# A change to a kernel

A Trainium2 kernel in Tile for eight cores. Each change is traced through the code before it is run; then its result is given, and at the end why.

## The inputs

From the reference program:

~~~python
kernel_name = 'mk_adaln_ffn_d1_seqx_r4_4a0a41'
~~~

The reference program's inputs, by name, type and shape, before any split over the cores:

~~~text
x: bfloat16 [2, 1024, 256]
cond_1024: bfloat16 [2, 256]
L0_cond_Wx: bfloat16 [256, 256]
L0_cond_Wh: bfloat16 [256, 256]
L0_cond_b: bfloat16 [256]
L0_ffn_gate_w: bfloat16 [8, 256]
L0_ffn_wg: bfloat16 [8, 1024, 256]
L0_ffn_wu: bfloat16 [8, 1024, 256]
L0_ffn_wd: bfloat16 [8, 256, 1024]
~~~

## The kernel

This version passes the check below. Parts that the changes do not touch are left out, as marked.

~~~python
import concourse.bass as bass
from concourse import mybir
from concourse.libnrt import (
    PhysicalAddress,
    get_dma_mask_from_physical,
    logical_to_physical_core_id,
)
from concourse.masks import make_identity
BF = mybir.dt.bfloat16
FH = mybir.dt.float16
F32 = mybir.dt.float32
ACT = mybir.ActivationFunctionType
OP = mybir.AluOpType
AX = mybir.AxisListType
L = 4
WARM = 18
STEPS = WARM + L
NG = -(-STEPS // L)
HALO = 32
TT = 128
XC = HALO + TT + L
MAX_DEFECT = 2.0 ** -8
CAP = 96
BIG = 256
NARM = 128
def input_shard_spec():
    return {}
def _peer(arm, rank):
    base = arm.logical - arm.logical % 8
    phys = logical_to_physical_core_id(base + rank, arm.node_id_4, trn_type="TRN2")
    legal = get_dma_mask_from_physical(int(arm) % 128, phys)
    return PhysicalAddress.from_phys(phys, node_id=arm.node_id_4), legal
def _pick(legal, first, n):
    out, k = 0, 0
    engines = [e for e in range(16) if legal >> e & 1]
    for i in range(n):
        out |= 1 << engines[(first + i) % len(engines)]
    return out
def _die_exchange(tc, cc, sem, done, dst, src):
    for arm in tc.SwitchCoreId([mybir.EngineType.Pool], n=NARM):
        me = arm.logical % 8
# ... lines 42 to 55 left out
ROWS = {
# ... lines 57 to 60 left out
}
def _return_rows(tc, cc, sem, done, dst, src, to):
    share = 16 // len(to)
    for arm in tc.SwitchCoreId([mybir.EngineType.Pool], n=NARM):
# ... lines 65 to 83 left out
def _dense_expert(tc, nc, d, er, hTs, wcol, acc, wn, wT, hidd, pa, wk, identb):
    for kind in range(2):
        nc.sync.dma_start(
            out=wn[kind][:], in_=d[kind][bass.ds(er, 1), :, :].rearrange("o (i p) h -> p (o i) h", p=128)
        )
    nc.sync.dma_start(
        out=wn[2][:], in_=d[2][bass.ds(er, 1), :, :].rearrange("o (t p) i -> p (o t) i", p=128)
    )
    for kind in range(3):
        for q in range(2):
            tpw = pa.tile([128, 1024], BF, name="tpwd", tag="A")
            for n in range(8):
                if kind < 2:
                    src_ = wn[kind][:, n, q * 128 : (q + 1) * 128]
                else:
                    it = q * 4 + n // 2
                    src_ = wn[2][:, n % 2, it * 128 : (it + 1) * 128]
                nc.tensor.transpose(tpw[:, n * 128 : (n + 1) * 128], src_, identb[:])
            nc.vector.tensor_copy(wT[kind][:, 0, q, :], tpw[:])
    wdT = wT[2][:, 0].rearrange("p q (i h) -> p (q i) h", h=256)
    for it in range(8):
        ps_ = []
        for kind in range(2):
            p_ = pa.tile([128, 256], F32, name="GU"[kind] + "d", tag="A")
            for k in range(2):
                nc.tensor.matmul(
                    p_[:], lhsT=wT[kind][:, 0, k, it * 128 : (it + 1) * 128], rhs=hTs[:, k, :],
                    start=(k == 0), stop=(k == 1),
                )
            ps_.append(p_)
        sgd = wk.tile([128, 256], BF, name="sgd")
        nc.scalar.activation(sgd[:], ps_[0][:], ACT.Silu)
        nc.vector.tensor_mul(hidd[:, it, :], ps_[1][:], sgd[:])
    for b in range(2):
        yp = pa.tile([128, 256], F32, name="ypd", tag="A")
        for it in range(8):
            nc.tensor.matmul(
                yp[:], lhsT=hidd[:, it, b * 128 : (b + 1) * 128], rhs=wdT[:, it, :],
                start=(it == 0), stop=(it == 7),
            )
        nc.vector.scalar_tensor_tensor(
            acc[:, b, :], yp[:], wcol(b), acc[:, b, :], op0=OP.mult, op1=OP.add
        )
def _exact(tc, nc, sb, pa, pb, wk, t, x, out, d, wn, wT, hidd):
    Wx, Wh, brow, gwT, h0x, identb = t
    Wh32 = sb.tile([128, 2, 256], F32, name="Wh32")
    nc.vector.tensor_copy(Wh32[:], Wh[:])
    hc = sb.tile([128, 2, 2], F32, name="hc")
    nc.vector.tensor_copy(hc[:], h0x[:, :, 1:3])
    io8 = sb.tile([128, 8], mybir.dt.int32, name="io8")
    nc.gpsimd.iota(io8[:], pattern=[[1, 8]], base=0, channel_multiplier=0)
    io8f = sb.tile([128, 8], F32, name="io8f")
    nc.vector.tensor_copy(io8f[:], io8[:])
    orow = sb.tile([1, 256], BF, name="orow")
    nc.vector.memset(orow[:], 1.0)
    xb = sb.tile([128, 2, 256], BF, name="xb")
    xTf = sb.tile([128, 2, 256], BF, name="xTf")
    XW = sb.tile([128, 2, 2, 128], F32, name="XW")
    hTf = sb.tile([128, 2, 2, 128], FH, name="hTf")
    m8f = sb.tile([128, 2, 8], F32, name="m8f")
    lsf = sb.tile([128, 2, 8], F32, name="lsf")
    ix = sb.tile([128, 2, 8], mybir.dt.uint32, name="ix")
    ixf = sb.tile([128, 2, 8], F32, name="ixf")
    pr = sb.tile([128, 2, 3], F32, name="pr")
    cw = sb.tile([128, 2, 8], F32, name="cw")
    one2 = sb.tile([128, 2, 8], F32, name="one2")
    acc = sb.tile([128, 2, 256], F32, name="acc2")
    ob = sb.tile([128, 2, 256], BF, name="ob")
    with tc.For_i(0, 8, 1) as i:
# ... lines 153 to 155 left out
        tp = pb.tile([128, 2, 256], BF, name="tpf", tag="B")
# ... lines 157 to 162 left out
        for m in range(2):
            ms = slice(m * 128, (m + 1) * 128)
            px = pa.tile([128, 256], F32, name="px", tag="A")
# ... lines 166 to 169 left out
        with tc.For_i(0, TT, 1) as tt:
            pz = pa.tile([128, 2, 2], F32, name="pz", tag="A")
# ... lines 172 to 177 left out
            z = wk.tile([128, 2, 2], F32, name="z")
# ... lines 179 to 181 left out
        lgf = pb.tile([128, 2, 8], F32, name="lgf", tag="B")
# ... lines 183 to 215 left out
def kernel(tc, ins, outs):
    nc = tc.nc
    E = mybir.EngineType
    with (
        tc.sbuf_pool(name="sb", bufs=1) as sb,
        tc.sbuf_pool(name="wk", bufs=3) as wk,
        tc.psum_pool(name="pa", bufs=4) as pa,
        tc.psum_pool(name="pb", bufs=4) as pb,
        tc.manual_schedule(engines={E.PE, E.Activation, E.DVE, E.SP}),
    ):
        _body(tc, nc, ins, outs[0], sb, wk, pa, pb)
def _body(tc, nc, ins, out, sb, wk, pa, pb):
    x, cond = ins["x"], ins["cond_1024"]
    Wx_d, Wh_d, b_d = ins["L0_cond_Wx"], ins["L0_cond_Wh"], ins["L0_cond_b"]
# ... lines 230 to 235 left out
    recv = [sb.tile([128, 4, 2, CAP], FH, name=f"recv{e}") for e in range(2)]
    yrecv = [sb.tile([CAP, 4, 256], BF, name=f"yrecv{e}") for e in range(2)]
    obuf = [[sb.tile([128, 2, 256], BF, name=f"obuf{q}{b}") for b in range(2)] for q in range(4)]
    chkb = sb.tile([128, 8, 12], FH, name="chkb")
    xm = sb.tile([128, 2, 256], BF, name="xm")
    xh = sb.tile([HALO, 2, 256], BF, name="xh")
    Wx = sb.tile([128, 2, 256], BF, name="Wx")
    Wh = sb.tile([128, 2, 256], BF, name="Wh")
    pid_s = nc.sync.partition_id()
    pid_a = nc.scalar.partition_id()
    hoff = nc.scalar.snap(((pid_a + 7) & 7) * TT + (TT - HALO))
    nc.scalar.dma_start(
        out=xh[:], in_=x[:, bass.ds(hoff, HALO), :].rearrange("b p d -> p b d")
    )
    nc.sync.dma_start(
        out=xm[:], in_=x[:, bass.ds(pid_s * TT, TT), :].rearrange("b p d -> p b d")
    )
    nc.scalar.dma_start(out=Wx[:], in_=Wx_d.rearrange("(k p) h -> p k h", p=128))
    nc.sync.dma_start(out=Wh[:], in_=Wh_d.rearrange("(k p) h -> p k h", p=128))
    dumb = sb.tile([128, 512], BF, name="dumb")
    nc.vector.memset(dumb[:], 0.0)
    warm = sb.tile([128, 1], F32, name="warm")
    nc.vector.memset(warm[:], 0.0)
    nc.scalar.activation(warm[:], warm[:], ACT.Silu)
    def warm_pe(n):
        dps = pa.tile([128, 512], F32, name="dps", tag="A")
        for i in range(n):
            nc.tensor.matmul(dps[:], lhsT=dumb[:, 0:128], rhs=dumb[:], start=True, stop=True)
    warm_pe(6)
    identb = sb.tile([128, 128], BF, name="identb")
    make_identity(nc, identb[:])
    brow = sb.tile([1, 256], BF, name="brow")
    nc.gpsimd.dma_start(out=brow[:], in_=b_d[None, :])
    small = sb.tile([2, 256], BF, name="small")
    nc.gpsimd.dma_start(out=small[:], in_=cond[:, :])
    gw = sb.tile([8, 256], BF, name="gw")
    nc.gpsimd.dma_start(out=gw[:], in_=gw_d[:, :])
    j_s = nc.sync.snap((pid_s & 3) * 2)
    wn = {}
    for e in range(2):
        for kind, d in ((0, wg_d), (1, wu_d)):
            t = sb.tile([128, 8, 256], BF, name=f"wn{kind}{e}")
# ... lines 278 to 282 left out
        t = sb.tile([128, 2, 1024], BF, name=f"wn2{e}")
# ... lines 284 to 288 left out
    cm = sb.tile([128, 2, 8], F32, name="cm")
# ... lines 290 to 292 left out
    ind = sb.tile([128, 2, XC], BF, name="ind")
    nc.vector.memset(ind[:], 0.0)
    nc.vector.memset(ind[0:1, :, :], 1.0)
    h0x = sb.tile([128, 2, 3], BF, name="h0x")
    nc.vector.memset(h0x[:], 0.0)
    aug = sb.tile([128, 256], BF, name="aug")
    nc.vector.memset(aug[:], 0.0)
    pid_v = nc.vector.partition_id()
    masks = sb.tile([128, 2], F32, name="masks")
# ... lines 302 to 309 left out
    tri = sb.tile([128, 128], BF, name="tri")
    nc.gpsimd.memset(tri[:], 1.0)
    nc.gpsimd.affine_select(
        out=tri[:], in_=tri[:], pattern=[[1, 128]], compare_op=OP.is_gt, fill=0.0,
        base=0, channel_multiplier=-1,
    )
    nc.gpsimd.affine_select(
        out=tri[:], in_=tri[:], pattern=[[1, 128]], compare_op=OP.not_equal, fill=-float(BIG),
        base=0, channel_multiplier=-1,
    )
    ones = sb.tile([128, 128], BF, name="ones")
    nc.gpsimd.memset(ones[:], 1.0)
    nc.gpsimd.memset(chkb[:], 0.0)
    iota_i = sb.tile([128, 4, CAP], mybir.dt.int32, name="iota_i")
    nc.gpsimd.iota(iota_i[:], pattern=[[0, 4], [1, CAP]], base=-BIG, channel_multiplier=0)
    iota1 = sb.tile([128, 4, CAP], BF, name="iota1")
    nc.gpsimd.tensor_copy(iota1[:], iota_i[:])
    for q in range(4):
        for b in range(2):
            nc.gpsimd.memset(obuf[q][b][:], 0.0)
    aps = pb.tile([3, 256], F32, name="aps", tag="B")
    nc.tensor.matmul(aps[:], lhsT=identb[0:1, 0:3], rhs=brow[:], start=True, stop=False)
    tp0 = pb.tile([128, 2, 2], BF, name="tp0", tag="B")
    for k in range(2):
        nc.tensor.transpose(tp0[:, k, :], small[0:2, k * 128 : (k + 1) * 128], identb[0:2, 0:2])
    nc.vector.tensor_copy(h0x[:, :, 1:3], tp0[:])
    xT = sb.tile([128, 2, 2, XC], BF, name="xT")
    nc.gpsimd.memset(xT[:, :, :, HALO + TT :], 0.0)
    tph = pb.tile([128, 2, 2, HALO], BF, name="tph", tag="B")
    for k in range(2):
        for b in range(2):
            nc.tensor.transpose(
                tph[:, k, b, :], xh[:, b, k * 128 : (k + 1) * 128], identb[0:HALO, 0:HALO]
            )
    nc.scalar.activation(xT[:, :, :, 0:HALO], tph[:], ACT.Copy, scale=masks[:, 0:1])
    for k in range(2):
        tp = pb.tile([128, 2, TT], BF, name="tpx", tag="B")
        for b in range(2):
            nc.tensor.transpose(tp[:, b, :], xm[:, b, k * 128 : (k + 1) * 128], identb[:])
        nc.vector.tensor_copy(xT[:, k, :, HALO : HALO + TT], tp[:])
    for k in range(2):
        nc.tensor.matmul(aps[:], lhsT=h0x[:, k, :], rhs=Wh[:, k, :], start=False, stop=(k == 1))
    nc.scalar.copy(aug[0:3, :], aps[:])
    def prefill(g):
        ps = pa.tile([128, 2, 2 * TT], F32, name="ps", tag="A")
        w0 = HALO - WARM + L * g
        jobs = []
        for src_ in (0, 1, 2):
            for m in range(2):
                ms = slice(m * 128, (m + 1) * 128)
                o = ps[:, m, :].rearrange("p (b t) -> p b t", b=2)
                if src_ < 2:
                    lhsT, rhs = Wx[:, src_, ms], xT[:, src_, :, w0 : w0 + TT]
                else:
                    lhsT, rhs = aug[:, ms], ind[:, :, w0 : w0 + TT]
                def job(o=o, lhsT=lhsT, rhs=rhs, first=(src_ == 0 and m == 0)):
                    nc.tensor.matmul(o, lhsT=lhsT, rhs=rhs, start=first, stop=False, skip_group_check=True)
                jobs.append(job)
        return ps, jobs
    ps, jobs = prefill(0)
    for jb in jobs[:4]:
        jb()
    for jb in jobs[4:]:
        jb()
    gwT = sb.tile([128, 2, 8], BF, name="gwT")
    tpg = pb.tile([128, 2, 8], BF, name="tpg", tag="B")
    for k in range(2):
        nc.tensor.transpose(tpg[:, k, :], gw[:, k * 128 : (k + 1) * 128], identb[0:8, 0:8])
    nc.vector.tensor_copy(gwT[:], tpg[:])
    identh = sb.tile([128, 128], FH, name="identh")
    nc.vector.tensor_copy(identh[:], identb[:])
    wT = [sb.tile([128, 2, 2, 1024], BF, name=f"wT{kind}") for kind in range(3)]
    wdT = wT[2][:].rearrange("p e q (i h) -> p e (q i) h", h=256)
    def wprep():
        for e in range(2):
            for kind in range(3):
                for q in range(2):
                    tpw = pb.tile([128, 1024], BF, name="tpw", tag="B")
                    for n in range(8):
                        if kind < 2:
                            src_ = wn[kind, e][:, n, q * 128 : (q + 1) * 128]
                        else:
                            it = q * 4 + n // 2
                            src_ = wn[2, e][:, n % 2, it * 128 : (it + 1) * 128]
                        nc.tensor.transpose(tpw[:, n * 128 : (n + 1) * 128], src_, identb[:])
                        if n == 7 and (e, kind, q) == (1, 2, 1):
                            nc.scalar.copy(wT[kind][:, e, q, :], tpw[:])
                        elif n == 7:
                            nc.vector.tensor_copy(wT[kind][:, e, q, :], tpw[:])
                        yield
    wp = wprep()
    hT = sb.tile([128, 2, 2 * TT], FH, name="hT")
    hw = sb.tile([128, 2, 64], FH, name="hw")
    hs = None
    nxt = None
    for n in range(STEPS):
        g, s = divmod(n, L)
        pv = ps[:].rearrange("p m (c s) -> p m c s", s=L)[:, :, :, s]
        if hs is not None:
            for m in range(2):
                for k in range(2):
                    nc.tensor.matmul(
                        pv[:, m, :], lhsT=Wh[:, k, m * 128 : (m + 1) * 128],
                        rhs=hs[:, k, :], start=False, stop=(k == 1),
                        skip_group_check=True,
                    )
        if n == WARM - 1:
            hs = hw[:]
        elif n < WARM:
            ht = wk.tile([128, 2, 64], FH, name="ht")
            hs = ht[:]
        else:
            hs = hT[:].rearrange("p m (c s) -> p m c s", s=L)[:, :, :, n - WARM]
        nc.scalar.activation(hs, pv, ACT.Tanh)
        if g + 1 < NG:
            if s == 0:
                nxt, jobs = prefill(g + 1)
            for jb in jobs[2 * s : 2 * s + 2]:
                jb()
        if 0 < n < STEPS - 1:
            for _ in range(7 if s == L - 1 or g == NG - 1 else 3 + s // 2):
                next(wp, None)
        if s == L - 1:
            ps = nxt
    lg = pb.tile([128, 2, 8], F32, name="lg", tag="B")
    for b in range(2):
        for k in range(2):
            nc.tensor.matmul(
                lg[:, b, :], lhsT=hT[:, k, b * TT : (b + 1) * TT], rhs=gwT[:, k, :],
                start=(b == 0 and k == 0), stop=(k == 1), skip_group_check=True,
            )
    th = pb.tile([128, 2, 256], FH, name="th", tag="B")
    for b in range(2):
        for k in range(2):
            nc.tensor.transpose(
                th[:, b, k * 128 : (k + 1) * 128], hT[:, k, b * TT : (b + 1) * TT], identh[:]
            )
    m8 = sb.tile([128, 2, 8], F32, name="m8")
    for b in range(2):
        nc.vector.max(m8[:, b, :], lg[:, b, :])
    sel = sb.tile([128, 2, 8], BF, name="sel")
    nc.vector.tensor_tensor(
        sel[:], lg[:], m8[:, :, 1:2].to_broadcast([128, 2, 8]), op=OP.is_ge
    )
    cnt = pb.tile([128, 2, 8], F32, name="cnt", tag="B")
    nc.tensor.matmul(cnt[:, 0, :], lhsT=tri[:], rhs=sel[:, 0, :], start=True, stop=True, skip_group_check=True)
    nc.tensor.matmul(cnt[:, 1, :], lhsT=tri[:], rhs=sel[:, 1, :], start=False, stop=False, skip_group_check=True)
    nc.tensor.matmul(cnt[:, 1, :], lhsT=ones[:], rhs=sel[:, 0, :], start=False, stop=True, skip_group_check=True)
    htok = sb.tile([128, 2, 256], FH, name="htok")
    nc.scalar.copy(htok[:], th[:])
    for _ in wp:
        pass
    tot = pb.tile([128, 8], F32, name="tot", tag="B")
    for b in range(2):
        nc.tensor.matmul(tot[:], lhsT=ones[:], rhs=sel[:, b, :], start=(b == 0), stop=(b == 1))
    P = [sb.tile([128, 2, 4, CAP], BF, name=f"P{par}") for par in range(2)]
    disp = [sb.tile([128, 4, 2, CAP], FH, name=f"disp{par}") for par in range(2)]
    def one_hot(par, b):
        nc.vector.tensor_tensor(
            P[par][:, b],
            iota1[:],
            cnt[:, b, :].rearrange("p (j e) -> p j e", e=2)[:, :, par : par + 1].to_broadcast([128, 4, CAP]),
            op=OP.is_equal,
        )
    def dispatch(par):
        dps_ = [pa.tile([128, 4, CAP], F32, name="dp", tag="A") for k in range(2)]
        for b in range(2):
            for k in range(2):
                nc.tensor.matmul(
                    dps_[k][:].rearrange("p e s -> p (e s)"),
                    lhsT=htok[:, b, k * 128 : (k + 1) * 128],
                    rhs=P[par][:, b].rearrange("p e s -> p (e s)"),
                    start=(b == 0), stop=(b == 1),
                )
        nc.scalar.copy(disp[par][:, :, 0, :], dps_[0][:])
        return lambda: nc.vector.tensor_copy(disp[par][:, :, 1, :], dps_[1][:])
    one_hot(0, 0)
    one_hot(0, 1)
    evac = dispatch(0)
    one_hot(1, 0)
    over = sb.tile([1, 16], mybir.dt.int32, name="over")
    tmax = sb.tile([1, 1], F32, name="tmax")
    nc.vector.tensor_reduce(tmax[:], tot[0:1, :], axis=AX.X, op=OP.max)
    nc.vector.tensor_scalar(over[:, 8:9], tmax[:], float(CAP), None, op0=OP.is_gt)
    evac()
    one_hot(1, 1)
    xr = sb.tile([128, 2, 256], F32, name="xr")
    nc.gpsimd.tensor_copy(xr[:], xm[:])
    dW = (wg_d, wu_d, wd_d)
    wnd = [sb.tile([128, 8, 256], BF, name="wnd0"), sb.tile([128, 8, 256], BF, name="wnd1"),
           sb.tile([128, 2, 1024], BF, name="wnd2")]
    wTd = [sb.tile([128, 1, 2, 1024], BF, name=f"wTd{kind}") for kind in range(3)]
    hidd = sb.tile([128, 8, 256], BF, name="hidd")
    any_over = nc.values_load(over[0:1, 8:9], min_val=0, max_val=1)
    with tc.If(any_over > 0):
        df = sb.tile([128, 2], F32, name="df")
        nc.vector.tensor_sub(df[:], m8[:, :, 0], m8[:, :, 1])
        nc.scalar.activation(df[:], df[:], ACT.Tanh, scale=0.5)
        wf = sb.tile([128, 2], F32, name="wf")
        nc.vector.tensor_scalar(wf[:], df[:], -0.5, 0.5, op0=OP.mult, op1=OP.add)
        wl = sb.tile([128, 2, 8], F32, name="wl")
        nc.vector.tensor_tensor(
            wl[:], lg[:], m8[:, :, 0:1].to_broadcast([128, 2, 8]), op=OP.is_ge
        )
        for b in range(2):
            nc.vector.tensor_scalar(wl[:, b, :], wl[:, b, :], df[:, b : b + 1], None, op0=OP.mult)
            nc.vector.scalar_tensor_tensor(
                wl[:, b, :], sel[:, b, :], wf[:, b : b + 1], wl[:, b, :], op0=OP.mult, op1=OP.add
            )
        nc.vector.scalar_tensor_tensor(
            wl[:], cnt[:], float(CAP - BIG), wl[:], op0=OP.is_ge, op1=OP.mult
        )
        nc.vector.tensor_scalar(over[:, 0:8], tot[0:1, :], float(CAP), None, op0=OP.is_gt)
        with tc.For_i(0, 8, 1) as eo:
            this = nc.values_load(over[0:1, bass.ds(eo, 1)], min_val=0, max_val=1)
            with tc.If(this > 0):
                _dense_expert(
                    tc, nc, dW, eo, hT[:], lambda b: wl[:, b, bass.ds(eo, 1)],
                    xr, wnd, wTd, hidd, pa, wk, identb,
                )
    dispatch(1)()
    is1 = sb.tile([128, 2, 8], F32, name="is1")
    dl = sb.tile([128, 2], F32, name="dl")
    th1 = sb.tile([128, 2], F32, name="th1")
    w2 = sb.tile([128, 2], F32, name="w2")
    wt = sb.tile([128, 2, 8], F32, name="wt")
    wtb = sb.tile([128, 2, 8], BF, name="wtb")
    nc.vector.tensor_sub(dl[:], m8[:, :, 0], m8[:, :, 1])
    nc.scalar.activation(th1[:], dl[:], ACT.Tanh, scale=0.5)
    def weigh(n):
        if n == 0:
            nc.vector.tensor_tensor(
# ... lines 542 to 544 left out
        elif n == 1:
            for b in range(2):
                nc.vector.tensor_scalar(
                    wt[:, b, :], is1[:, b, :], th1[:, b : b + 1], None, op0=OP.mult
                )
        elif n == 2:
            for b in range(2):
                nc.vector.scalar_tensor_tensor(
                    wtb[:, b, :], sel[:, b, :], w2[:, b : b + 1], wt[:, b, :], op0=OP.mult, op1=OP.add
                )
    Pw = [sb.tile([128, 2, 4, CAP], BF, name=f"Pw{par}") for par in range(2)]
    PT = [sb.tile([CAP, 4, 2, TT], BF, name=f"PT{par}") for par in range(2)]
    def combine_weights(par, b):
        nc.gpsimd.tensor_tensor(
            Pw[par][:, b],
            P[par][:, b],
            wtb[:, b, :].rearrange("p (j e) -> p j e", e=2)[:, :, par : par + 1].to_broadcast([128, 4, CAP]),
            op=OP.mult,
        )
    def combine_matrix(par):
        for h in range(2):
            tpp = pb.tile([CAP, 2, 2, TT], BF, name="tpp", tag="B")
            for j in range(2):
                for b in range(2):
                    nc.tensor.transpose(tpp[:, j, b, :], Pw[par][:, b, 2 * h + j, :], identb[:])
            if h == 0:
                nc.scalar.copy(PT[par][:, 0:2], tpp[:])
            else:
                nc.vector.tensor_copy(PT[par][:, 2:4], tpp[:])
    groups = [list(range(8))]
    with tc.collective(
# ... lines 576 to 578 left out
    ) as cc:
        s_d0, s_d1, s_y0, s_y1, s_c, s_done, *s_o = cc.sems
        for par, s_d in ((0, s_d0), (1, s_d1)):
# ... lines 582 to 586 left out
        N = 4 * CAP
        hid = [sb.tile([128, 8, N], BF, name=f"hid{e}") for e in range(2)]
        def gate_up(e, it):
            G = pa.tile([128, N], F32, name="G", tag="A")
            U = pa.tile([128, N], F32, name="U", tag="A")
            for kind, ps_ in ((0, G), (1, U)):
                for k in range(2):
                    nc.tensor.matmul(
                        ps_[:], lhsT=wT[kind][:, e, k, it * 128 : (it + 1) * 128],
                        rhs=recv[e][:, :, k, :], start=(k == 0), stop=(k == 1),
                    )
            sg = wk.tile([128, N], BF, name="sg")
            nc.scalar.activation(sg[:], G[:], ACT.Silu)
            nc.vector.tensor_mul(hid[e][:, it, :], U[:], sg[:])
        def down(e, t):
            yp = pb.tile([128, 256], F32, name="yp", tag="B")
            for it in range(8):
                nc.tensor.matmul(
                    yp[:], lhsT=hid[e][:, it, t * 128 : (t + 1) * 128], rhs=wdT[:, e, it, :],
                    start=(it == 0), stop=(it == 7),
                )
            nc.scalar.copy(ysend[e][:, t, :], yp[:])
        def give_back(e, sem, to):
            _return_rows(
                tc, cc, sem, s_done,
                lambda r, q0, rows, e=e: yrecv[e][q0 : q0 + rows, r, :],
                lambda t, p0, rows, e=e: ysend[e][p0 : p0 + rows, t, :],
                to=to,
            )
        ysend = [sb.tile([128, 3, 256], BF, name=f"ysend{e}") for e in range(2)]
        dd = sb.tile([128, 2, 2, 31], F32, name="dd")
        chk = sb.tile([128, 12], FH, name="chk")
        hwv = hw[:].rearrange("p m (b c) -> p m b c", b=2)
        hTv = hT[:].rearrange("p m (b c s) -> p m b c s", b=2, s=L)[:, :, :, :, L - 1]
        def check(n):
            if n == 0:
                nc.gpsimd.tensor_sub(dd[:], hwv[:, :, :, 1:], hTv[:, :, :, 0:31])
                nc.vector.tensor_tensor(chk[:, 1:3], m8[:, :, 1], m8[:, :, 2], op=OP.is_equal)
            elif n == 1:
                nc.vector.tensor_reduce(
                    chk[:, 0:1], dd[:], axis=AX.XYZ, op=OP.max, apply_absolute_value=True
                )
                nc.gpsimd.memset(chk[:, 3:4], 0.0)
            elif n == 2:
                nc.gpsimd.tensor_copy(
                    chk[:, 4:8].rearrange("p (m b) -> p m b", b=2), hwv[:, :, :, 0]
                )
                nc.gpsimd.tensor_copy(
                    chk[:, 8:12].rearrange("p (m b) -> p m b", b=2), hTv[:, :, :, 31]
                )
            else:
                for arm in tc.SwitchCoreId([mybir.EngineType.Pool], n=NARM):
                    me = arm.logical % 8
                    pa0, legal = _peer(arm, 0)
                    tr = [
                        bass.RemoteDMATransfer(
                            dma_engine_mask=_pick(legal, 0, 4),
                            srcs=[bass.Src(chk[:])],
                            dsts=[bass.Dst(chkb[:, me], rid=pa0.rid, pnc=pa0.pnc, write_sem=s_c.sem)],
                        )
                    ]
                    cc.remote_dma_fused(tr, local_sem=s_done)
                    if me == 0:
                        cc.wait_inc(s_c, 32, acquire=[chkb[:]])
        bd = sb.tile([128, 7, 4], F32, name="bd")
        fl = sb.tile([128, 2], F32, name="fl")
        okb = sb.tile([128, 1], BF, name="okb")
        bad = sb.tile([1, 1], mybir.dt.int32, name="bad")
        def verdict(n):
# ... lines 656 to 665 left out
            else:
                okn = pb.tile([1, 1], F32, name="okn", tag="B")
# ... lines 668 to 696 left out
        ops = [pb.tile([128, 256], F32, name="op_", tag="B") for b in range(2)]
# ... lines 698 to 707 left out
        osend = [sb.tile([128, 256], BF, name=f"osend{b}") for b in range(2)]
# ... lines 709 to 744 left out
~~~

## The check

Each version is built for the chip and then run in the instruction-level simulator with its race detector on. The run must end, and the outputs must be finite and agree with the reference within bounds. A version can fail by a data race, a semaphore race, a deadlock, NaN or inf, wrong values, a read of memory that it has not written, or a refusal by the build. The simulator fills memory that was never written with NaN and refuses most reads of bytes that still belong to an earlier tile. Tile gives a tile its slot at its first write; tiles of one tag take their slots in the order in which the code first writes them, while other ready work may be reordered; a deadlock over slots is found when the kernel is built.

## Change 1, to the kernel above

~~~diff
--- before.py
+++ after.py
@@ -125,7 +125,11 @@
             acc[:, b, :], yp[:], wcol(b), acc[:, b, :], op0=OP.mult, op1=OP.add
         )
 def _exact(tc, nc, sb, pa, pb, wk, t, x, out, d, wn, wT, hidd):
-    Wx, Wh, brow, gwT, h0x, identb = t
+    Wx, Wh, brow, gwTp, h0x, identb = t
+    gwT = sb.tile([128, 2, 8], BF, name="gwTe")
+    nc.vector.tensor_copy(
+        gwT[:].rearrange("p k (j e) -> p k j e", e=2), gwTp[:].rearrange("p k (e j) -> p k j e", e=2)
+    )
     Wh32 = sb.tile([128, 2, 256], F32, name="Wh32")
     nc.vector.tensor_copy(Wh32[:], Wh[:])
     hc = sb.tile([128, 2, 2], F32, name="hc")
@@ -241,26 +245,25 @@
     xh = sb.tile([HALO, 2, 256], BF, name="xh")
     Wx = sb.tile([128, 2, 256], BF, name="Wx")
     Wh = sb.tile([128, 2, 256], BF, name="Wh")
+    dumb = sb.tile([128, 512], BF, name="dumb")
+    warm = sb.tile([128, 1], F32, name="warm")
+    nc.vector.memset(warm[:], 0.0)
+    nc.vector.memset(dumb[:], 0.0)
+    nc.scalar.activation(warm[:], warm[:], ACT.Silu)
     pid_s = nc.sync.partition_id()
-    pid_a = nc.scalar.partition_id()
-    hoff = nc.scalar.snap(((pid_a + 7) & 7) * TT + (TT - HALO))
-    nc.scalar.dma_start(
-        out=xh[:], in_=x[:, bass.ds(hoff, HALO), :].rearrange("b p d -> p b d")
-    )
     nc.sync.dma_start(
         out=xm[:], in_=x[:, bass.ds(pid_s * TT, TT), :].rearrange("b p d -> p b d")
     )
+    hoff = nc.sync.snap(((pid_s + 7) & 7) * TT + (TT - HALO))
+    nc.sync.dma_start(
+        out=xh[:], in_=x[:, bass.ds(hoff, HALO), :].rearrange("b p d -> p b d")
+    )
     nc.scalar.dma_start(out=Wx[:], in_=Wx_d.rearrange("(k p) h -> p k h", p=128))
-    nc.sync.dma_start(out=Wh[:], in_=Wh_d.rearrange("(k p) h -> p k h", p=128))
-    dumb = sb.tile([128, 512], BF, name="dumb")
-    nc.vector.memset(dumb[:], 0.0)
-    warm = sb.tile([128, 1], F32, name="warm")
-    nc.vector.memset(warm[:], 0.0)
-    nc.scalar.activation(warm[:], warm[:], ACT.Silu)
-    def warm_pe(n):
-        dps = pa.tile([128, 512], F32, name="dps", tag="A")
+    nc.scalar.dma_start(out=Wh[:], in_=Wh_d.rearrange("(k p) h -> p k h", p=128))
+    def warm_pe(n, w=512):
         for i in range(n):
-            nc.tensor.matmul(dps[:], lhsT=dumb[:, 0:128], rhs=dumb[:], start=True, stop=True)
+            nc.tensor.matmul(dps[:, 0:w], lhsT=dumb[:, 0:128], rhs=dumb[:, 0:w], start=True, stop=True)
+    dps = pb.tile([128, 512], F32, name="dps", tag="B")
     warm_pe(6)
     identb = sb.tile([128, 128], BF, name="identb")
     make_identity(nc, identb[:])
@@ -320,71 +323,88 @@
     ones = sb.tile([128, 128], BF, name="ones")
     nc.gpsimd.memset(ones[:], 1.0)
     nc.gpsimd.memset(chkb[:], 0.0)
-    iota_i = sb.tile([128, 4, CAP], mybir.dt.int32, name="iota_i")
-    nc.gpsimd.iota(iota_i[:], pattern=[[0, 4], [1, CAP]], base=-BIG, channel_multiplier=0)
-    iota1 = sb.tile([128, 4, CAP], BF, name="iota1")
+    iota_i = sb.tile([128, CAP, 4], mybir.dt.int32, name="iota_i")
+    nc.gpsimd.iota(iota_i[:], pattern=[[1, CAP], [0, 4]], base=-BIG, channel_multiplier=0)
+    iota1 = sb.tile([128, CAP, 4], BF, name="iota1")
     nc.gpsimd.tensor_copy(iota1[:], iota_i[:])
     for q in range(4):
         for b in range(2):
             nc.gpsimd.memset(obuf[q][b][:], 0.0)
-    aps = pb.tile([3, 256], F32, name="aps", tag="B")
-    nc.tensor.matmul(aps[:], lhsT=identb[0:1, 0:3], rhs=brow[:], start=True, stop=False)
+    xT = sb.tile([128, 2, 2, XC], BF, name="xT")
+    nc.gpsimd.memset(xT[:, :, :, HALO + TT :], 0.0)
+    for k in range(2):
+        tp = pb.tile([128, 2, TT], BF, name="tpx", tag="B")
+        for b in range(2):
+            nc.tensor.transpose(tp[:, b, :], xm[:, b, k * 128 : (k + 1) * 128], identb[:])
+        nc.vector.tensor_copy(xT[:, k, :, HALO : HALO + TT], tp[:])
+    tph = pb.tile([128, 2, 2, HALO], BF, name="tph", tag="B")
+    for k in range(2):
+        for b in range(2):
+            nc.tensor.transpose(
+                tph[:, k, b, :], xh[:, b, k * 128 : (k + 1) * 128], identb[0:HALO, 0:HALO]
+            )
+    nc.scalar.activation(xT[:, :, :, 0:HALO], tph[:], ACT.Copy, scale=masks[:, 0:1])
     tp0 = pb.tile([128, 2, 2], BF, name="tp0", tag="B")
     for k in range(2):
         nc.tensor.transpose(tp0[:, k, :], small[0:2, k * 128 : (k + 1) * 128], identb[0:2, 0:2])
     nc.vector.tensor_copy(h0x[:, :, 1:3], tp0[:])
-    xT = sb.tile([128, 2, 2, XC], BF, name="xT")
-    nc.gpsimd.memset(xT[:, :, :, HALO + TT :], 0.0)
-    tph = pb.tile([128, 2, 2, HALO], BF, name="tph", tag="B")
-    for k in range(2):
-        for b in range(2):
-            nc.tensor.transpose(
-                tph[:, k, b, :], xh[:, b, k * 128 : (k + 1) * 128], identb[0:HALO, 0:HALO]
-            )
-    nc.scalar.activation(xT[:, :, :, 0:HALO], tph[:], ACT.Copy, scale=masks[:, 0:1])
-    for k in range(2):
-        tp = pb.tile([128, 2, TT], BF, name="tpx", tag="B")
-        for b in range(2):
-            nc.tensor.transpose(tp[:, b, :], xm[:, b, k * 128 : (k + 1) * 128], identb[:])
-        nc.vector.tensor_copy(xT[:, k, :, HALO : HALO + TT], tp[:])
-    for k in range(2):
-        nc.tensor.matmul(aps[:], lhsT=h0x[:, k, :], rhs=Wh[:, k, :], start=False, stop=(k == 1))
-    nc.scalar.copy(aug[0:3, :], aps[:])
+    h0m = sb.tile([128, 2, 2], BF, name="h0m")
+    nc.vector.tensor_scalar(h0m[:], tp0[:], masks[:, 1:2], None, op0=OP.mult)
     def prefill(g):
-        ps = pa.tile([128, 2, 2 * TT], F32, name="ps", tag="A")
+        ps = [pa.tile([128, 2, TT], F32, name="ps", tag="A") for b in range(2)]
         w0 = HALO - WARM + L * g
         jobs = []
+        for b in range(2):
+            for src_ in (0, 1, 2):
+                for m in range(2):
+                    ms = slice(m * 128, (m + 1) * 128)
+                    if src_ < 2:
+                        lhsT, rhs = Wx[:, src_, ms], xT[:, src_, b, w0 : w0 + TT]
+                    else:
+                        lhsT, rhs = aug[:, ms], ind[:, b, w0 : w0 + TT]
+                    def job(o=ps[b][:, m, :], lhsT=lhsT, rhs=rhs, first=(src_ == 0 and m == 0)):
+                        nc.tensor.matmul(o, lhsT=lhsT, rhs=rhs, start=first, stop=False, skip_group_check=True)
+                    jobs.append(job)
+        return ps, jobs
+    def prefill0(ps, s, b):
+        w0 = HALO - WARM
         for src_ in (0, 1, 2):
             for m in range(2):
                 ms = slice(m * 128, (m + 1) * 128)
-                o = ps[:, m, :].rearrange("p (b t) -> p b t", b=2)
                 if src_ < 2:
-                    lhsT, rhs = Wx[:, src_, ms], xT[:, src_, :, w0 : w0 + TT]
+                    lhsT, rhs = Wx[:, src_, ms], xT[:, src_, b, w0 : w0 + TT]
                 else:
-                    lhsT, rhs = aug[:, ms], ind[:, :, w0 : w0 + TT]
-                def job(o=o, lhsT=lhsT, rhs=rhs, first=(src_ == 0 and m == 0)):
-                    nc.tensor.matmul(o, lhsT=lhsT, rhs=rhs, start=first, stop=False, skip_group_check=True)
-                jobs.append(job)
-        return ps, jobs
-    ps, jobs = prefill(0)
-    for jb in jobs[:4]:
-        jb()
-    for jb in jobs[4:]:
-        jb()
+                    lhsT, rhs = brow[:, ms], ind[0:1, b, w0 : w0 + TT]
+                nc.tensor.matmul(
+                    step_of(ps[b][:], s)[:, m, :], lhsT=lhsT,
+                    rhs=rhs.rearrange("p (c s) -> p c s", s=L)[:, :, s],
+                    start=(s == 0 and src_ == 0 and m == 0), stop=False, skip_group_check=True,
+                )
+        if s == WARM % L:
+            for m in range(2):
+                for k in range(2):
+                    nc.tensor.matmul(
+                        ps[b][:, m, WARM : WARM + 1], lhsT=Wh[:, k, m * 128 : (m + 1) * 128],
+                        rhs=h0m[:, k, b : b + 1], start=False, stop=False, skip_group_check=True,
+                    )
+    def step_of(t, s):
+        return t.rearrange("p m (c s) -> p m c s", s=L)[:, :, :, s]
+    ps = [pa.tile([128, 2, TT], F32, name="ps", tag="A") for b in range(2)]
+    warm_pe(2, 128)
+    for b in range(2):
+        prefill0(ps, 0, b)
     gwT = sb.tile([128, 2, 8], BF, name="gwT")
-    tpg = pb.tile([128, 2, 8], BF, name="tpg", tag="B")
-    for k in range(2):
-        nc.tensor.transpose(tpg[:, k, :], gw[:, k * 128 : (k + 1) * 128], identb[0:8, 0:8])
-    nc.vector.tensor_copy(gwT[:], tpg[:])
     identh = sb.tile([128, 128], FH, name="identh")
     nc.vector.tensor_copy(identh[:], identb[:])
     wT = [sb.tile([128, 2, 2, 1024], BF, name=f"wT{kind}") for kind in range(3)]
     wdT = wT[2][:].rearrange("p e q (i h) -> p e (q i) h", h=256)
+    late = []
     def wprep():
         for e in range(2):
             for kind in range(3):
                 for q in range(2):
-                    tpw = pb.tile([128, 1024], BF, name="tpw", tag="B")
+                    pool, tag = (pa, "A") if late else (pb, "B")
+                    tpw = pool.tile([128, 1024], BF, name="tpw", tag=tag)
                     for n in range(8):
                         if kind < 2:
                             src_ = wn[kind, e][:, n, q * 128 : (q + 1) * 128]
@@ -398,93 +418,128 @@
                             nc.vector.tensor_copy(wT[kind][:, e, q, :], tpw[:])
                         yield
     wp = wprep()
-    hT = sb.tile([128, 2, 2 * TT], FH, name="hT")
-    hw = sb.tile([128, 2, 64], FH, name="hw")
-    hs = None
-    nxt = None
+    def small_things(n):
+        if n == 0:
+            aps = pb.tile([3, 256], F32, name="aps", tag="B")
+            nc.tensor.matmul(aps[:], lhsT=identb[0:1, 0:3], rhs=brow[:], start=True, stop=False)
+            for k in range(2):
+                nc.tensor.matmul(aps[:], lhsT=h0x[:, k, :], rhs=Wh[:, k, :], start=False, stop=(k == 1))
+            nc.vector.tensor_copy(aug[0:3, :], aps[:])
+        elif n == 1:
+            tpg = pb.tile([128, 2, 8], BF, name="tpg", tag="B")
+            for k in range(2):
+                nc.tensor.transpose(tpg[:, k, :], gw[:, k * 128 : (k + 1) * 128], identb[0:8, 0:8])
+            nc.vector.tensor_copy(
+                gwT[:].rearrange("p k (e j) -> p k e j", e=2),
+                tpg[:].rearrange("p k (j e) -> p k e j", e=2),
+            )
+            nc.vector.tensor_copy(identh[:], identb[:])
+    hT = [sb.tile([128, 2, TT], FH, name=f"hT{b}") for b in range(2)]
+    hw = [sb.tile([128, 2, 32], FH, name=f"hw{b}") for b in range(2)]
+    hs = [None, None]
+    lg = th = None
+    def route(b):
+        for k in range(2):
+            nc.tensor.matmul(
+                lg[:, b, :], lhsT=hT[b][:, k, :], rhs=gwT[:, k, :],
+                start=(b == 0 and k == 0), stop=(k == 1), skip_group_check=True,
+            )
+        for k in range(2):
+            nc.tensor.transpose(th[:, b, k * 128 : (k + 1) * 128], hT[b][:, k, :], identh[:])
     for n in range(STEPS):
         g, s = divmod(n, L)
-        pv = ps[:].rearrange("p m (c s) -> p m c s", s=L)[:, :, :, s]
-        if hs is not None:
-            for m in range(2):
-                for k in range(2):
-                    nc.tensor.matmul(
-                        pv[:, m, :], lhsT=Wh[:, k, m * 128 : (m + 1) * 128],
-                        rhs=hs[:, k, :], start=False, stop=(k == 1),
-                        skip_group_check=True,
-                    )
-        if n == WARM - 1:
-            hs = hw[:]
-        elif n < WARM:
-            ht = wk.tile([128, 2, 64], FH, name="ht")
-            hs = ht[:]
-        else:
-            hs = hT[:].rearrange("p m (c s) -> p m c s", s=L)[:, :, :, n - WARM]
-        nc.scalar.activation(hs, pv, ACT.Tanh)
-        if g + 1 < NG:
-            if s == 0:
-                nxt, jobs = prefill(g + 1)
-            for jb in jobs[2 * s : 2 * s + 2]:
-                jb()
-        if 0 < n < STEPS - 1:
-            for _ in range(7 if s == L - 1 or g == NG - 1 else 3 + s // 2):
+        if s == 0 and g + 1 < NG:
+            nxt, jobs = prefill(g + 1)
+            jobs = iter(jobs)
+        for b in range(2):
+            pv = step_of(ps[b][:], s)
+            if n > 0:
+                for m in range(2):
+                    for k in range(2):
+                        nc.tensor.matmul(
+                            pv[:, m, :], lhsT=Wh[:, k, m * 128 : (m + 1) * 128],
+                            rhs=hs[b][:, k, :], start=False, stop=(k == 1),
+                            skip_group_check=True,
+                        )
+            if n == WARM - 1:
+                hs[b] = hw[b][:]
+            elif n < WARM:
+                ht = wk.tile([128, 2, 32], FH, name=f"ht{b}")
+                hs[b] = ht[:]
+            else:
+                hs[b] = step_of(hT[b][:], n - WARM)
+            nc.scalar.activation(hs[b], pv, ACT.Tanh)
+            half = 2 * n + b
+            if n == STEPS - 1:
+                if b == 0:
+                    lg = pb.tile([128, 2, 8], F32, name="lg", tag="B")
+                    th = pb.tile([128, 2, 256], FH, name="th", tag="B")
+                    for _ in range(3):
+                        next(wp, None)
+                else:
+                    route(0)
+                    route(1)
+                continue
+            if n < L - 1:
+                prefill0(ps, s + 1, b)
+            if half in (0, 2):
+                small_things(half // 2)
+            if n < 2:
+                continue
+            if g == 0:
+                for _ in range(3):
+                    next(jobs)()
+                continue
+            k = (2 - half % 2) if g + 1 < NG else 0
+            for _ in range(k):
+                next(jobs)()
+            for _ in range(3 - k):
                 next(wp, None)
         if s == L - 1:
             ps = nxt
-    lg = pb.tile([128, 2, 8], F32, name="lg", tag="B")
-    for b in range(2):
-        for k in range(2):
-            nc.tensor.matmul(
-                lg[:, b, :], lhsT=hT[:, k, b * TT : (b + 1) * TT], rhs=gwT[:, k, :],
-                start=(b == 0 and k == 0), stop=(k == 1), skip_group_check=True,
-            )
-    th = pb.tile([128, 2, 256], FH, name="th", tag="B")
-    for b in range(2):
-        for k in range(2):
-            nc.tensor.transpose(
-                th[:, b, k * 128 : (k + 1) * 128], hT[:, k, b * TT : (b + 1) * TT], identh[:]
-            )
+    late.append(True)
     m8 = sb.tile([128, 2, 8], F32, name="m8")
+    sel = sb.tile([128, 2, 8], BF, name="sel")
     for b in range(2):
         nc.vector.max(m8[:, b, :], lg[:, b, :])
-    sel = sb.tile([128, 2, 8], BF, name="sel")
-    nc.vector.tensor_tensor(
-        sel[:], lg[:], m8[:, :, 1:2].to_broadcast([128, 2, 8]), op=OP.is_ge
-    )
+        nc.vector.tensor_tensor(
+            sel[:, b, :], lg[:, b, :], m8[:, b, 1:2].to_broadcast([128, 8]), op=OP.is_ge
+        )
     cnt = pb.tile([128, 2, 8], F32, name="cnt", tag="B")
     nc.tensor.matmul(cnt[:, 0, :], lhsT=tri[:], rhs=sel[:, 0, :], start=True, stop=True, skip_group_check=True)
-    nc.tensor.matmul(cnt[:, 1, :], lhsT=tri[:], rhs=sel[:, 1, :], start=False, stop=False, skip_group_check=True)
-    nc.tensor.matmul(cnt[:, 1, :], lhsT=ones[:], rhs=sel[:, 0, :], start=False, stop=True, skip_group_check=True)
+    nc.tensor.matmul(cnt[:, 1, :], lhsT=ones[:], rhs=sel[:, 0, :], start=False, stop=False, skip_group_check=True)
+    nc.tensor.matmul(cnt[:, 1, :], lhsT=tri[:], rhs=sel[:, 1, :], start=False, stop=True, skip_group_check=True)
     htok = sb.tile([128, 2, 256], FH, name="htok")
-    nc.scalar.copy(htok[:], th[:])
-    for _ in wp:
-        pass
+    for b in range(2):
+        nc.scalar.copy(htok[:, b, :], th[:, b, :])
+    cnt16 = sb.tile([128, 2, 8], BF, name="cnt16")
+    P = [sb.tile([128, 2, CAP, 4], BF, name=f"P{par}") for par in range(2)]
+    disp = [sb.tile([128, 4, 2, CAP], FH, name=f"disp{par}") for par in range(2)]
+    def spread(t, par, b):
+        return t[:, b, None, 4 * par : 4 * par + 4].to_broadcast([128, CAP, 4])
+    def one_hot(par, b):
+        nc.vector.tensor_tensor(P[par][:, b], iota1[:], spread(cnt16, par, b), op=OP.is_equal)
+    def dispatch(par):
+        dps_ = [pa.tile([128, CAP, 4], F32, name="dp", tag="A") for k in range(2)]
+        for b in range(2):
+            for k in range(2):
+                nc.tensor.matmul(
+                    dps_[k][:].rearrange("p s j -> p (s j)"),
+                    lhsT=htok[:, b, k * 128 : (k + 1) * 128],
+                    rhs=P[par][:, b].rearrange("p s j -> p (s j)"),
+                    start=(b == 0), stop=(b == 1),
+                )
+        nc.scalar.copy(disp[par][:, :, 0, :], dps_[0][:].rearrange("p s j -> p j s"))
+        return lambda: nc.vector.tensor_copy(
+            disp[par][:, :, 1, :], dps_[1][:].rearrange("p s j -> p j s")
+        )
+    nc.vector.tensor_copy(cnt16[:, 0, :], cnt[:, 0, :])
+    one_hot(0, 0)
+    nc.vector.tensor_copy(cnt16[:, 1, :], cnt[:, 1, :])
+    one_hot(0, 1)
     tot = pb.tile([128, 8], F32, name="tot", tag="B")
     for b in range(2):
         nc.tensor.matmul(tot[:], lhsT=ones[:], rhs=sel[:, b, :], start=(b == 0), stop=(b == 1))
-    P = [sb.tile([128, 2, 4, CAP], BF, name=f"P{par}") for par in range(2)]
-    disp = [sb.tile([128, 4, 2, CAP], FH, name=f"disp{par}") for par in range(2)]
-    def one_hot(par, b):
-        nc.vector.tensor_tensor(
-            P[par][:, b],
-            iota1[:],
-            cnt[:, b, :].rearrange("p (j e) -> p j e", e=2)[:, :, par : par + 1].to_broadcast([128, 4, CAP]),
-            op=OP.is_equal,
-        )
-    def dispatch(par):
-        dps_ = [pa.tile([128, 4, CAP], F32, name="dp", tag="A") for k in range(2)]
-        for b in range(2):
-            for k in range(2):
-                nc.tensor.matmul(
-                    dps_[k][:].rearrange("p e s -> p (e s)"),
-                    lhsT=htok[:, b, k * 128 : (k + 1) * 128],
-                    rhs=P[par][:, b].rearrange("p e s -> p (e s)"),
-                    start=(b == 0), stop=(b == 1),
-                )
-        nc.scalar.copy(disp[par][:, :, 0, :], dps_[0][:])
-        return lambda: nc.vector.tensor_copy(disp[par][:, :, 1, :], dps_[1][:])
-    one_hot(0, 0)
-    one_hot(0, 1)
     evac = dispatch(0)
     one_hot(1, 0)
     over = sb.tile([1, 16], mybir.dt.int32, name="over")
@@ -493,6 +548,8 @@
     nc.vector.tensor_scalar(over[:, 8:9], tmax[:], float(CAP), None, op0=OP.is_gt)
     evac()
     one_hot(1, 1)
+    for _ in wp:
+        pass
     xr = sb.tile([128, 2, 256], F32, name="xr")
     nc.gpsimd.tensor_copy(xr[:], xm[:])
     dW = (wg_d, wu_d, wd_d)
@@ -519,12 +576,22 @@
         nc.vector.scalar_tensor_tensor(
             wl[:], cnt[:], float(CAP - BIG), wl[:], op0=OP.is_ge, op1=OP.mult
         )
-        nc.vector.tensor_scalar(over[:, 0:8], tot[0:1, :], float(CAP), None, op0=OP.is_gt)
+        by_e = lambda t: t.rearrange("p (e j) -> p j e", e=2)
+        wle = sb.tile([128, 2, 4, 2], F32, name="wle")
+        for b in range(2):
+            nc.vector.tensor_copy(wle[:, b], by_e(wl[:, b, :]))
+        nc.vector.tensor_scalar(
+            over[:, 0:8].rearrange("p (j e) -> p j e", e=2), by_e(tot[0:1, :]), float(CAP), None, op0=OP.is_gt
+        )
+        hTc = sb.tile([128, 2, 2 * TT], FH, name="hTc")
+        for b in range(2):
+            nc.vector.tensor_copy(hTc[:, :, b * TT : (b + 1) * TT], hT[b][:])
         with tc.For_i(0, 8, 1) as eo:
             this = nc.values_load(over[0:1, bass.ds(eo, 1)], min_val=0, max_val=1)
             with tc.If(this > 0):
                 _dense_expert(
-                    tc, nc, dW, eo, hT[:], lambda b: wl[:, b, bass.ds(eo, 1)],
+                    tc, nc, dW, eo, hTc[:],
+                    lambda b: wle[:, b].rearrange("p j e -> p (j e)")[:, bass.ds(eo, 1)],
                     xr, wnd, wTd, hidd, pa, wk, identb,
                 )
     dispatch(1)()
@@ -552,21 +619,16 @@
                 nc.vector.scalar_tensor_tensor(
                     wtb[:, b, :], sel[:, b, :], w2[:, b : b + 1], wt[:, b, :], op0=OP.mult, op1=OP.add
                 )
-    Pw = [sb.tile([128, 2, 4, CAP], BF, name=f"Pw{par}") for par in range(2)]
+    Pw = [sb.tile([128, 2, CAP, 4], BF, name=f"Pw{par}") for par in range(2)]
     PT = [sb.tile([CAP, 4, 2, TT], BF, name=f"PT{par}") for par in range(2)]
     def combine_weights(par, b):
-        nc.gpsimd.tensor_tensor(
-            Pw[par][:, b],
-            P[par][:, b],
-            wtb[:, b, :].rearrange("p (j e) -> p j e", e=2)[:, :, par : par + 1].to_broadcast([128, 4, CAP]),
-            op=OP.mult,
-        )
+        nc.vector.tensor_tensor(Pw[par][:, b], P[par][:, b], spread(wtb, par, b), op=OP.mult)
     def combine_matrix(par):
         for h in range(2):
             tpp = pb.tile([CAP, 2, 2, TT], BF, name="tpp", tag="B")
             for j in range(2):
                 for b in range(2):
-                    nc.tensor.transpose(tpp[:, j, b, :], Pw[par][:, b, 2 * h + j, :], identb[:])
+                    nc.tensor.transpose(tpp[:, j, b, :], Pw[par][:, b, :, 2 * h + j], identb[:])
             if h == 0:
                 nc.scalar.copy(PT[par][:, 0:2], tpp[:])
             else:
@@ -616,11 +678,11 @@
         ysend = [sb.tile([128, 3, 256], BF, name=f"ysend{e}") for e in range(2)]
         dd = sb.tile([128, 2, 2, 31], F32, name="dd")
         chk = sb.tile([128, 12], FH, name="chk")
-        hwv = hw[:].rearrange("p m (b c) -> p m b c", b=2)
-        hTv = hT[:].rearrange("p m (b c s) -> p m b c s", b=2, s=L)[:, :, :, :, L - 1]
+        last = [step_of(hT[b][:], L - 1) for b in range(2)]
         def check(n):
             if n == 0:
-                nc.gpsimd.tensor_sub(dd[:], hwv[:, :, :, 1:], hTv[:, :, :, 0:31])
+                for b in range(2):
+                    nc.gpsimd.tensor_sub(dd[:, :, b, :], hw[b][:, :, 1:], last[b][:, :, 0:31])
                 nc.vector.tensor_tensor(chk[:, 1:3], m8[:, :, 1], m8[:, :, 2], op=OP.is_equal)
             elif n == 1:
                 nc.vector.tensor_reduce(
@@ -628,12 +690,9 @@
                 )
                 nc.gpsimd.memset(chk[:, 3:4], 0.0)
             elif n == 2:
-                nc.gpsimd.tensor_copy(
-                    chk[:, 4:8].rearrange("p (m b) -> p m b", b=2), hwv[:, :, :, 0]
-                )
-                nc.gpsimd.tensor_copy(
-                    chk[:, 8:12].rearrange("p (m b) -> p m b", b=2), hTv[:, :, :, 31]
-                )
+                for b in range(2):
+                    nc.gpsimd.tensor_copy(chk[:, 4 + 2 * b : 6 + 2 * b], hw[b][:, :, 0])
+                    nc.gpsimd.tensor_copy(chk[:, 8 + 2 * b : 10 + 2 * b], last[b][:, :, 31])
             else:
                 for arm in tc.SwitchCoreId([mybir.EngineType.Pool], n=NARM):
                     me = arm.logical % 8
~~~

### Trace

1. Hunks in order.
 - `_exact`: copies `gwTp` into a new `gwTe` with its 8 columns reordered.
 - Head: `xh` and `Wh` change DMA queue; `pid_a` goes; `dps` moves from pa tag A to pb tag B.
 - `iota_i`/`iota1` become `[128, CAP, 4]`; the `tpx`/`tph`/`tp0` order changes; `h0m` is new.
 - `prefill` yields two tiles, one per b, with 12 jobs; `prefill0` fills group 0 step by step.
 - `wprep` may use pa once `late` is set; `small_things` and `route` are new; `hT`, `hw`, `hs` are split by b.
 - `P`, `Pw`, `dp` take slot-major layout; `cnt16` is bf16; the `wp` drain moves.
 - The If block gains `wle` and `hTc`; `combine_weights` moves to VectorE; `chk` is written in (b m) order.

2. Does the job iterator run dry? `prefill` makes 2·3·2 = 12 jobs. In group 0, n=2 and n=3 take 3 per half: 2·2·3 = 12. In groups 1 to 4 (n=4 to 19), b=0 takes 2 and b=1 takes 1, so 3 per step and 12 per group. At n=20, g=5 and `k` is 0. The counts match, and each group is full before `ps = nxt`.

3. pa slots (4). Group 0 takes 2 and group 1 takes 2. Group 2's b=0 tile is first written at n=4, after `tanh` of n=3, b=0, the last read of the old b=0 tile. Its b=1 tile is job 6, at n=6, long after `tanh` of n=3, b=1. Every release precedes its reuse in code order.

4. PSUM bits in group 0. Each `ps[b]` has its own bank. `start=(s == 0 and src_ == 0 and m == 0)` clears that bank's bits once. The Trainium skill (PSUM) says a flagged matmul clears the bits over the whole bank, and that a strided output sets only the columns it addresses. So s=1, 2, 3 find their columns clear, overwrite with `src_` 0, and then add. m=1 at s=0 is equally clear. Steps 1, 2, 3 are emitted at n=0, 1, 2, each before its `pv` read. Nothing unwritten is read.

5. Is h0 added at the right place? Group 0's window starts at 32-18 = 14, so token 0 (column 32) is local column 18 = `WARM`, with s=2 = `WARM % L`. `prefill0(ps, 2, b)` runs at n=1 and its extra matmul writes column 18 after `src_` 0 to 2. `h0m` comes from `tp0` times `masks[:, 1:2]`. The bias row is `brow` with `ind[0:1]`, the values `aug` row 0 would hold, since `h0x[:, :, 0]` is zero. The fills of `masks` and of `ind` rows 1 and 2 are left out, so whether column 1 is the core-0 flag cannot be read here. Groups 1 to 5 keep `aug` and `ind`.

6. Who writes `aug` before group 1's jobs? `small_things(0)` runs at half 0 and the first job at n=2. `gwT` is written at half 2 and first used in `route` at n=21. `step_of` is defined before its first call, and `dps` before `warm_pe(6)`.

7. pb at the start (4 slots): `dps`, `tpx`, `tpx`, `tph`. `tp0` needs a fifth, and takes the first `tpx` slot once its VectorE copy, earlier in code, is done. `dps` stays live to `warm_pe(2, 128)`, and `aps` follows with three slots cycling. No cycle.

8. pb at the end. Draws of `wp`: 3 per step for n=4 to 19 = 48, n=20 gives 6, n=21 gives 3; total 57. Eight per tile, so draw 57 is the first transpose of tile 7 (counting from 0), which stays open in pb. Then `lg`, `th` and `cnt` are written: 4 slots held. Could `tot` wait for ever? `lg` and `cnt` live into the If, and tile 7 is drained only after `one_hot(1, 1)`. But `th` ends with the two `nc.scalar.copy(htok...)`, which precede `tot` in code and need only `route`. So `tot` takes `th`'s slot. Tile 6 was copied at draw 56, giving `cnt` its slot. Tiles 8 to 11 start with `late` set and use pa, where the `dp` pair is evacuated by `nc.scalar.copy` and `evac()`, both earlier. This closes.

9. Layout of experts. `gwT` column e·4+j holds expert 2j+e, so `lg`, `sel`, `cnt`, `tot`, `wtb` follow it. `spread` takes `4 * par : 4 * par + 4`, giving j for e=par, as the old `(j e)` view did. In the If, `by_e` puts `wl` and `tot` back into j, e order, so `eo` indexes true experts; `hTc` rebuilds 256 columns. `_exact` reverses the order too, from `(e j)` into `(j e)`.

10. Is bf16 exact for `cnt16`? A selected token has -256 + rank, rank at most 255; an unselected one has 0 to 255. Integers to magnitude 256 fit eight significant bits. `iota1` runs -256 to -161. Equality stays exact.

11. The reordered `cnt` matmuls: b=0 starts the bank; `ones` overwrites the clear b=1 columns, `tri` adds. Same sum.

12. `dp` is 96·4·4 = 1536 bytes, within a bank. The flattened `(s j)` output is viewed `p j s` when copied to `disp`, whose shape is unchanged. `Pw[par][:, b, :, 2 * h + j]` is a `[128, 96]` view with step 4; the transpose puts slots on 96 partitions as `tpp` expects.

13. `combine_weights` on VectorE reads three SBUF tiles, all starting at partition 0, so the different-quadrant hazard of the Trainium skill (VectorE) does not arise. Its call sites are left out; it needs `wtb`, as before.

14. `chk[:, 4:8]` and `chk[:, 8:12]` both change from (m b) to (b m), so element i still pairs hw with hT of the same m and b. `verdict` is partly left out; an elementwise difference is unaffected. `dd[:, :, b, :]` and its inputs are `[128, 2, 31]`.

15. `hT[b]` is written at s = n-18 = 0 to 3; `hw[b]` at n=17. Both are complete before `route(0)` and `route(1)`, at n=21 after both tanh calls. `lg` starts once at b=0, k=0, and b=1 lands on clear columns. `identh` is copied twice with equal values.

16. `pid_a` has no printed use left; `hoff` now lives on sync with the DMA that uses it. SBUF growth is about 1.2 KiB (`hTc` mostly).

17. Weighing: no printed line yields a fault. The riskiest new access is `tot`'s first write with all four pb slots held; it closes on `nc.scalar.copy(htok[:, b, :], th[:, b, :])`. The remaining doubt is the unseen fill of `masks` and `ind`. The forecast is a pass.

Verdict before the run: it passes the check (chance of passing: 83 in 100).

### Result

The version passed the check.

## Why change 1 passed

A near version deadlocked:

~~~text
concourse.bass_interp.DeadlockException: Deadlock detected!
Tile tpwd_864 (needed by I-834, BassTileLoopBlock from kernel.py::586) is waiting for a slot of tag 'A' of pool 'pa' (bufs=4); only 2 of that tag's slots are held (by cnt_710, lg_684), but this control-flow block can't start until as many are free as its body uses.
If the tiles on a line above must be live at the same time, raise bufs= for their tag or give some of them another tag.
Core 0, ins I-2941, BassTileRelease from test.py::544 deadlocked waiting for instruction I-1015, InstTensorScalarPtr from kernel.py::124 to complete in instruction I-2941
[cut]
~~~

From that version to this one:

~~~diff
--- before.py
+++ after.py
@@ -399,9 +399,11 @@
     wT = [sb.tile([128, 2, 2, 1024], BF, name=f"wT{kind}") for kind in range(3)]
     wdT = wT[2][:].rearrange("p e q (i h) -> p e (q i) h", h=256)
+    late = []
     def wprep():
         for e in range(2):
             for kind in range(3):
                 for q in range(2):
-                    tpw = pb.tile([128, 1024], BF, name="tpw", tag="B")
+                    pool, tag = (pa, "A") if late else (pb, "B")
+                    tpw = pool.tile([128, 1024], BF, name="tpw", tag=tag)
                     for n in range(8):
                         if kind < 2:
@@ -471,6 +473,6 @@
             if n == STEPS - 1:
                 if b == 0:
-                    lg = pa.tile([128, 2, 8], F32, name="lg", tag="A")
-                    th = pa.tile([128, 2, 256], FH, name="th", tag="A")
+                    lg = pb.tile([128, 2, 8], F32, name="lg", tag="B")
+                    th = pb.tile([128, 2, 256], FH, name="th", tag="B")
                     for _ in range(3):
                         next(wp, None)
@@ -496,4 +498,5 @@
         if s == L - 1:
             ps = nxt
+    late.append(True)
     m8 = sb.tile([128, 2, 8], F32, name="m8")
     sel = sb.tile([128, 2, 8], BF, name="sel")
@@ -503,5 +506,5 @@
             sel[:, b, :], lg[:, b, :], m8[:, b, 1:2].to_broadcast([128, 8]), op=OP.is_ge
         )
-    cnt = pa.tile([128, 2, 8], F32, name="cnt", tag="A")
+    cnt = pb.tile([128, 2, 8], F32, name="cnt", tag="B")
     nc.tensor.matmul(cnt[:, 0, :], lhsT=tri[:], rhs=sel[:, 0, :], start=True, stop=True, skip_group_check=True)
     nc.tensor.matmul(cnt[:, 1, :], lhsT=ones[:], rhs=sel[:, 0, :], start=False, stop=False, skip_group_check=True)
~~~

The place most exposed is the PSUM slot budget at `with tc.For_i(0, 8, 1) as eo:`. Its body, `_dense_expert`, draws `tpwd`, the gate and up tiles and `ypd` from pool `pa`, tag `A`, which has `bufs=4`. The message states the rule that decides here: this control-flow block can't start until as many slots of that tag are free as its body uses.

In the near version `lg`, `th` and `cnt` were `pa` tiles. The message names `cnt_710` and `lg_684` as holders, so two slots were left and the body needed more than two; it does not print the exact need. The release in the last line waits for I-1015, likely the `nc.vector.scalar_tensor_tensor(` in `_dense_expert`, which cannot run while the block cannot start; the message does not name the tile being released. Why `lg` and `cnt` are still held there is not stated.

Here `lg = pb.tile(`, `th = pb.tile(` and `cnt = pb.tile(` put them under tag `B`, which the printed body never draws. What remains in `pa` ends before the block in code: the `dp` pair is read out by `nc.scalar.copy(disp[par][:, :, 0, :]` and `evac()`, and the late `tpw` tiles by their own copies. `dispatch(1)()` comes after the If. `pb` still serves `tot`, because `th` ends with the `htok` copies.

On a chip. No chip run of this version is shown, and a pass in the simulator leaves that open.

The trace in hindsight. The forecast was right. Step 8 came closest: it counted the `pb` slots, noted that `lg` and `cnt` "live into the If", and saw the `dp` pair leave `pa`. It never asked what `pa` the loop block needs, so step 17's "riskiest new access" misses the place that broke nearby.

Step 7, "aps follows with three slots cycling": false. `warm_pe(2, 128)` precedes `small_things(0)` in code, so `dps` is finished and four slots can cycle.

Step 13, "reads three SBUF tiles": false. It reads `P` and `wtb`, two, and writes `Pw`.

In this run no check failed over `masks` and `ind` (step 5), the `combine_weights` calls (13) or `verdict` (14); those doubts rested on left-out lines.

To carry over. When long-lived PSUM tiles change pool or tag, check that at each Tile loop or If block whose body uses none of the tiles that the tag holds across it, the tag still has as many free slots as the block's body uses.
